# A change to a kernel

A Trainium2 kernel in raw Bass. Each change is traced through the code before it is run; then its result is given, and at the end why.

## The inputs

From the reference program:

~~~python
kernel_name = 'mk_flamingo_gated_d1_seqx_r8_79acd5'
~~~

The reference program's inputs, by name, type and shape:

~~~text
x: float32 [2, 512, 128]
ctx_1024: float32 [2, 154, 128]
g_xattn: float32 [1]
g_ffn: float32 [1]
L0_xattn_Wq: float32 [128, 128]
L0_xattn_Wk: float32 [128, 128]
L0_xattn_Wv: float32 [128, 128]
L0_xattn_Wo: float32 [128, 128]
L0_ffn_Wr: float32 [128, 8]
L0_ffn_W1: float32 [8, 128, 512]
L0_ffn_b1: float32 [8, 512]
L0_ffn_W2: float32 [8, 512, 128]
L0_ffn_b2: float32 [8, 128]
~~~

## The kernel

This version passes the check below. Parts that the changes do not touch are left out, as marked.

~~~python
from contextlib import ExitStack
import concourse.bass as bass
from concourse import mybir
F32 = mybir.dt.float32
F32R = mybir.dt.float32r
BF16 = mybir.dt.bfloat16
F16 = mybir.dt.float16
U32 = mybir.dt.uint32
ALU = mybir.AluOpType
ACT = mybir.ActivationFunctionType
AX = mybir.AxisListType
P = 128
B, S, D = 2, 512, 128
C = 154
H, HD = 16, 8
T = B * S
NT = T // P
QT = S // P
C1 = C - P
CP = P + 32
Q1 = S - P
E, F = 8, 512
FC = F // P
TOPK = 2
CAP = max(1, int(T * 1.25 / E))
SLOTS = TOPK * CAP
ST = -(-SLOTS // P)
LAST = SLOTS - (ST - 1) * P
ROW = 132
SCALE = float(HD) ** -0.5
NEG = -1e30
EPS = 1e-5
FAR = 8192.0
OW = HD + 1
NG = 4 * B
VW = 32
SPLIT_FIRST = 4
PRODUCTS = ((0, 0), (0, 1), (1, 0))
PARTS = 3
def groups_of_heads(qt):
    if qt == 0:
        return [(4 * n, 4, P) for n in range(4)]
    return [(0, 3, C), (3, 3, C), (6, 3, C), (9, 3, C), (12, 2, C), (14, 2, C)]
def build(nc, x, ctxT, gx, gf, wqT, wkT, wvT, woT, wr, w1, b1T, w2, b2T, out):
    with ExitStack() as stack:
        def sb(name, shape, dt=F32):
            return stack.enter_context(nc.sbuf_tensor(name, shape, dt))
        def psum(name, shape, dt=F32):
            return stack.enter_context(nc.psum_tensor(name, shape, dt))
        def sem(name):
            return stack.enter_context(nc.semaphore(name))
        slots = nc.dram_tensor("slots", (E * SLOTS, ROW), F32, kind="Internal").ap()
        results = nc.dram_tensor("results", (TOPK * T, D), F32, kind="Internal").ap()
        X = sb("X", [P, NT, D])
        CT = sb("CT", [P, B, P + 4 * 32])
        WQ, WK, WV, WO = (sb(n, [P, D]) for n in ("WQ", "WK", "WV", "WO"))
        WR = sb("WR", [P, E])
# ... lines 58 to 61 left out
        G = sb("G", [P, 2])
        zeros = sb("zeros", [P, D])
        slot0 = sb("slot0", [P, ROW])
        identf = sb("identf", [P, P])
        identb = sb("identb", [P, P], BF16)
        head_mask = sb("head_mask", [P, 4, 4])
        block_mask = sb("block_mask", [P, 4])
        minus_raw = sb("minus_raw", [P, 4, 2])
        minus_one = sb("minus_one", [P, 1])
# ... lines 71 to 74 left out
        fold = sb("fold", [P, 4, OW])
# ... lines 76 to 78 left out
        base = sb("base", [P, TOPK, E])
# ... lines 80 to 97 left out
        k_pack = w1_all[:, SPLIT_FIRST * 2 * F:SPLIT_FIRST * 2 * F + 4 * B * CP].rearrange(
            "p (i b k) -> p i b k", i=4, b=B)
        k1 = shared[:, B * H * C:B * H * C + B * 4 * P].rearrange("p (b i j k) -> p b i j k", b=B, i=4, j=4)
        vs = sb("vs", [P, 2 * B, H, PARTS, HD], BF16)
        v0 = sb("v0", [P, B, H, VW], BF16)
        v1 = sb("v1", [P, B, 4, 4, VW], BF16)
        top = sb("top", [P, B, QT, H])
        top2 = sb("top2", [P, QT, H, 4 * HD], BF16)
        p0_all = sb("p0_all", [P, 2 * 4 * S])
        p0 = p0_all[:, :].rearrange("p (t j q) -> p t j q", t=2, j=4)
        p1 = sb("p1", [P, 2, Q1])
        parts_all = sb("parts_all", [P, 2 * 2 * 4 * S], F16)
        p0_part = parts_all[:, :].rearrange("p (t w j q) -> p t w j q", t=2, w=2, j=4)
        pack_raw = parts_all[:, 0:2 * 2 * 2 * 4 * P].bitcast(F32).rearrange(
            "p (k w i j s d) -> p k w i j s d", k=2, w=2, i=4, j=4, s=4)
        w_late = p0_all[:, :].rearrange("p (e w f) -> p e w f", e=E - SPLIT_FIRST, w=2)
        p1_part = sb("p1_part", [P, 2, 2, Q1], F16)
        oT = sb("oT", [P, 2, S])
        v_rest = oT[:, :, :].rearrange("p w (b d) -> p w b d", b=2 * B)
        inv = sb("inv", [P, NG, QT, 4])
        attn = sb("attn", [P, QT, 4, 4, HD])
        attnT = CT[:, :, :].rearrange("p b k -> p (b k)")
# ... lines 120 to 144 left out
        def w1_whole(e):
            return W1[:, e % 2] if e < SPLIT_FIRST else w_late[:, e - SPLIT_FIRST, 0]
        def w2_whole(e):
            return W2[:, e % 2] if e < SPLIT_FIRST else w_late[:, e - SPLIT_FIRST, 1].rearrange(
                "p (c d) -> p c d", c=FC)
        def w2_part(e):
            return w2_low[:, e] if e < SPLIT_FIRST else w2_high[:, e - SPLIT_FIRST]
# ... lines 152 to 157 left out
        sc = psum("sc", [P, 4, 512])
        sc1 = psum("sc1", [P, 512])
        av = psum("av", [P, 512])
# ... lines 161 to 167 left out
        consts1, consts2, consts3 = sem("consts1"), sem("consts2"), sem("consts3")
        laid = sem("laid")
        vec_step = sem("vec_step")
        var_ready, rstd_ready, xn_ready = sem("var_ready"), sem("rstd_ready"), sem("xn_ready")
        kv_ps, kT_ready, v_copied, v_ready = (sem(n) for n in ("kv_ps", "kT_ready", "v_copied", "v_ready"))
        minus_ready, k_packed_ps, k_packed = sem("minus_ready"), sem("k_packed_ps"), sem("k_packed")
        q_packed_ps, q_packed = sem("q_packed_ps"), sem("q_packed")
        kT_split, kTr_first, kTr_ready, k_ready = sem("kT_split"), sem("kTr_first"), sem("kTr_ready"), sem("k_ready")
        xnT_ps, xnT_ready, q_ps, q_high, q_ready = (
            sem(n) for n in ("xnT_ps", "xnT_ready", "q_ps", "q_high", "q_ready"))
        turn_full, turn_free = sem("turn_full"), sem("turn_free")
        top_ready, pack_raw_ready, pack_ready = sem("top_ready"), sem("pack_raw_ready"), sem("pack_ready")
        sc_full, sc_free, pv_done = sem("sc_full"), sem("sc_free"), sem("pv_done")
        p_low, p1_low = sem("p_low"), sem("p1_low")
        oT_ready = sem("oT_ready")
        w_high, w_split, w_late_split = sem("w_high"), sem("w_split"), sem("w_late_split")
        fold_made = sem("fold_made")
        cleared, v_part, v_left = sem("cleared"), sem("v_part"), sem("v_left")
        gate_ready = sem("gate_ready")
        rows_ready = sem("rows_ready")
        onehot_ready, slot_ready = sem("onehot_ready"), sem("slot_ready")
# ... lines 189 to 203 left out
        blocks = ((0, QT), (QT, QT + 2), (QT + 2, NT))
        LATER = [(1, 0), (2, 0), (1, 1), (2, 1), (1, 2), (2, 2), (1, 3), (1, 4), (2, 3), (2, 4)]
        NPIECES = 4
        BESIDE = [(6, 0, 1), (7, 0, 2)]
        BEHIND = [(5, 0, 0), (7, 0, 3), (8, 0, 4)]
# ... lines 209 to 212 left out
        FIRST_HEADS = 6
        def maxima_beside(g, n):
            todo = maxima_todo[sum(shares[:g + 1]):sum(shares[:g + 2])]
            cut = (0, 1, 2, 3, None)
            return todo[cut[n]:cut[n + 1]]
# ... lines 218 to 225 left out
        def fold_use(g):
            return sum(t[0] != "pack" for t in turns[:turns.index(("fold", g)) + 1])
        block = stack.enter_context(nc.Block())
        @block.sync
        def _(sp):
# ... lines 231 to 240 left out
            sp.dma_start(G[:, 0:1], gx.partition_broadcast(P)).then_inc(small_in, 16)
            sp.dma_start(G[:, 1:2], gf.partition_broadcast(P)).then_inc(small_in, 16)
            sp.dma_start(WR[:, :], wr).then_inc(small_in, 16)
            sp.dma_start(B1[:, :, :], b1T).then_inc(small_in, 16)
            sp.dma_start(WO[:, :], woT).then_inc(wo_in, 16)
            sp.dma_start(B2[:, :], b2T).then_inc(wo_in, 16)
            for e in range(E):
                if 2 <= e < SPLIT_FIRST:
                    sp.wait_ge(w_split, e - 1)
                if e == SPLIT_FIRST:
                    sp.wait_ge(p_low, 2 * NG)
                sp.dma_start(w1_whole(e), w1[e]).then_inc(w_in[e], 16)
                sp.dma_start(w2_whole(e), w2[e].rearrange("(c p) d -> p c d", p=P)).then_inc(w_in[e], 16)
            sp.wait_ge(sent, 16 * NT * TOPK)
            for e in range(E):
                full = slots[e * SLOTS:e * SLOTS + (ST - 1) * P, :].rearrange("(n p) r -> p n r", p=P)
                sp.dma_start(xs[:, e, 0:ST - 1, :], full).then_inc(xs_in[e], 16)
                sp.dma_start(xs[0:LAST, e, ST - 1, :],
                             slots[e * SLOTS + (ST - 1) * P:(e + 1) * SLOTS, :]).then_inc(xs_in[e], 16)
# ... lines 260 to 270 left out
        def _(pool):
            steps = [0]
            def step(ins):
                steps[0] += 1
                ins.then_inc(pool_step, 1)
                pool.wait_ge(pool_step, steps[0])
# ... lines 277 to 293 left out
            def packing(dst, part_of):
                for pair, part in enumerate(part_of):
                    m = dst[:, part, :, :, pair, :]
                    last = pool.affine_select(out=m, in_=m, compare_op=ALU.not_equal, fill=1.0, base=0,
                                              pattern=[[-HD, 4], [-32, 4], [-1, HD]], channel_multiplier=1)
                return last
            def root(tiles, n):
                pool.wait_ge(var_ready, n)
                nc.gpsimd.tensor_tensor(rstd[:, slice(*tiles)], mean_var[:, slice(*tiles), 1],
                                        half[:, slice(*tiles)], ALU.pow).then_inc(rstd_ready, 1)
            step(pool.memset(mask_q[:, :, :], 0.0))
            pool.affine_select(out=mask_q[:, :, :], in_=mask_q[:, :, :], compare_op=ALU.is_ge, fill=NEG,
                               base=0, pattern=[[0, 4], [-1, P]], channel_multiplier=1)
            pool.tensor_copy(identb[:, :], identf[:, :]).then_inc(consts2, 1)
            root((0, QT), 1)
            pool.wait_ge(ctx_in, 32)
            for b in range(B):
                pool.tensor_copy(CT[:, b, CP:P + 4 * 32].rearrange("p (j k) -> p j k", k=32),
                                 CT[:, b, P:CP].unsqueeze(1).to_broadcast([P, 3, 32])).then_inc(ctx_rep, 1)
            pool.wait_ge(cleared, 1)
            packing(pack_raw[:, 0], [kp for kp, qp in PRODUCTS]).then_inc(pack_raw_ready, 1)
            packing(pack_raw[:, 1], [qp for kp, qp in PRODUCTS]).then_inc(pack_raw_ready, 1)
            root((QT, NT), 2)
            pool.wait_ge(cleared, 2)
            step(pool.memset(v0[:, :, :, PARTS * HD:PARTS * HD + 1], 1.0))
            for j in range(4):
                step(pool.memset(v1[32 * j:32 * j + C1, :, :, j, PARTS * HD:PARTS * HD + 1], 1.0))
            step(pool.memset(block_mask[:, :], 1.0))
            step(pool.affine_select(out=block_mask[:, :], in_=block_mask[:, :], compare_op=ALU.is_ge,
                                    fill=0.0, base=0, pattern=[[-32, 4]], channel_multiplier=1))
            step(pool.affine_select(out=block_mask[:, :], in_=block_mask[:, :], compare_op=ALU.is_ge,
                                    fill=0.0, base=31, pattern=[[32, 4]], channel_multiplier=-1))
            def keys_for_max(b, h0):
                pool.tensor_tensor(kTr[:, b, h0:H],
                                   kT_part[:, 0, b, 0:C].unsqueeze(1).to_broadcast([P, H - h0, C]),
                                   head_mask[:, :, :].rearrange("p i j -> p (i j)")[:, h0:H].unsqueeze(2)
                                   .to_broadcast([P, H - h0, C]), ALU.mult).then_inc(kTr_ready, 1)
# ... lines 331 to 336 left out
            for j in range(4):
                m = mask_k1[32 * j:32 * j + 32, :]
                step(pool.affine_select(out=m, in_=m, compare_op=ALU.is_ge, fill=NEG, base=0,
                                        pattern=[[1, 32]], channel_multiplier=-1))
            pool.memset(ones[:, :], 1.0).then_inc(consts3, 1)
            pool.wait_ge(k_packed, 4)
            for b in range(B):
                pool.wait_ge(v_part, b + 1)
                pool.tensor_tensor(v_rest[:, b].rearrange("p b (h d) -> p b h d", h=H),
                                   v_rest[:, 1 - b].rearrange("p b (h d) -> p b h d", h=H),
                                   vs[:, :, :, b, :], ALU.subtract).then_inc(v_left, 1)
                pool.tensor_tensor(k1[:, b], k_pack[:, :, b, P:CP].unsqueeze(2).to_broadcast([P, 4, 4, 32]),
                                   block_mask[:, :].unsqueeze(1).unsqueeze(3).to_broadcast([P, 4, 4, 32]),
                                   ALU.mult).then_inc(k_ready, 1)
            step(pool.memset(fold[:, :, :], 0.0))
            for part in range(PARTS + 1):
                cols = fold[:, :, 0:HD] if part < PARTS else fold[:, :, HD:OW]
                step(pool.affine_select(out=cols, in_=cols, compare_op=ALU.not_equal, fill=1.0,
                                        base=-HD * part, pattern=[[-32, 4], [-1, HD if part < PARTS else 1]],
                                        channel_multiplier=1))
            pool.memset(upto[:, :], 1.0).then_inc(fold_made, 1)
            keys_for_max(1, 0)
            pool.wait_ge(fold_made, 1)
# ... lines 360 to 369 left out
            pool.iota(rows[:, :, D], pattern=[[TOPK * P, NT]], base=0, channel_multiplier=TOPK,
                      allow_small_or_imprecise_dtypes=True).then_inc(consts3, 1)
            def split_weights(n):
                e = n // 2
                pool.wait_ge(w_in[e], 32)
                w, part = ((w1_whole(e), w1_part[:, e]), (w2_whole(e), w2_part(e)))[n % 2]
                step(pool.tensor_copy(part[:, 0], w))
                last = pool.tensor_tensor(part[:, 1], w, part[:, 0], ALU.subtract)
                if n % 2:
                    last.then_inc(w_split, 1)
            splits = [0]
            for g in range(NG):
                if g == 6:
                    root(blocks[0], 3)
                t = g % 2
                pool.wait_ge(sc_free, 3 * g + 3)
                if g >= 2:
                    pool.wait_ge(pv_done, g - 1)
                pool.tensor_tensor(p1_part[:, t, 1], p1[:, t], p1_part[:, t, 0], ALU.subtract).then_inc(p1_low, 1)
                while splits[0] < min(3 * (g + 1) // 2 + (g > 0), 2 * SPLIT_FIRST):
                    split_weights(splits[0])
                    splits[0] += 1
            pool.wait_ge(laid, 32)
            pool.wait_ge(consts3, 2)
            for k, (t0, t1) in enumerate(blocks):
                pool.wait_ge(slot_ready, k + 1)
# ... lines 396 to 413 left out
        def _(act):
# ... lines 415 to 418 left out
            def turned_rows(b):
                act.wait_ge(xnT_ps, b + 1)
                act.activation(xnT[:, b, :], sc[:, b, :], ACT.Copy).then_inc(xnT_ready, 1)
            def high_queries(b):
                act.wait_ge(q_ps, b + 1)
                act.activation(qT[:, 0, b, :], sc[:, 2 + b, :], ACT.Copy).then_inc(q_high, 1)
            def packing(n):
                act.wait_ge(pack_raw_ready, n + 1)
                act.activation((pack_k, pack_q)[n][:, :, :, :, :, :], pack_raw[:, n], ACT.Copy).then_inc(pack_ready, 1)
# ... lines 428 to 432 left out
                act.wait_ge(k_packed_ps, i + 1)
                act.activation(k_pack[:, i], (sc1, av)[i % 2][:, 0:B * CP].rearrange("p (b k) -> p b k", b=B),
                               ACT.Identity, bias=minus_one[:, :]).then_inc(k_packed, 1)
            def split_values(part):
                if part:
                    act.wait_ge(v_left, part)
                else:
                    act.wait_ge(v_copied, 1)
                act.activation(vs[:, :, :, part, :],
                               v_rest[:, (part + 1) % 2].rearrange("p b (h d) -> p b h d", h=H),
                               ACT.Copy).then_inc(v_part, 1)
            turned_rows(1)
            packing(1)
            act.wait_ge(kv_ps, 2)
            act.activation(v_rest[:, 1].rearrange("p b d -> p (b d)"), av[:, :],
                           ACT.Copy).then_inc(v_copied, 1)
            split_values(0)
            high_queries(1)
            def pack(g):
                act.wait_ge(q_packed_ps, g + 1)
                act.activation(q_pack[:, g % 4, g // 4, :], turn[turns.index(("pack", g)) % 2][:, :],
                               ACT.Copy).then_inc(q_packed, 1)
            act.wait_ge(k_packed, 4)
            pack(0)
            split_values(1)
            act.wait_ge(small_in, 64)
            act.activation(gate[:, :], G[:, :], ACT.Tanh).then_inc(gate_ready, 1)
            def high_weights(e):
                act.wait_ge(w_in[e], 32)
                act.activation(w1_part[:, e, 0], w1_whole(e), ACT.Copy)
                act.activation(w2_part(e)[:, 0], w2_whole(e), ACT.Copy).then_inc(w_high, 1)
            def copy_values(g):
                act.wait_ge(pv_done, g + 1)
                if g >= 2:
                    act.wait_ge(turn_full, fold_use(g - 2))
                act.activation(oT[:, g % 2, :], av[:, :], ACT.Copy).then_inc(oT_ready, 1)
            for g in range(NG):
                t = g % 2
                if g >= 2:
                    act.wait_ge(p_low, 2 * g - 2)
                    act.wait_ge(p1_low, g - 1)
                    act.wait_ge(pv_done, g - 1)
                for pair in range(2):
                    heads = slice(2 * pair, 2 * pair + 2)
                    act.wait_ge(sc_full, 3 * g + pair + 1)
                    act.activation(p0[:, t, heads, :], sc[:, heads, :], ACT.Exp, scale=SCALE)
                    act.activation(p0_part[:, t, 0, heads, :], sc[:, heads, :], ACT.Exp,
                                   scale=SCALE).then_inc(sc_free, 1)
                if g + 1 < NG:
                    pack(g + 1)
                act.wait_ge(sc_full, 3 * g + 3)
                act.activation(p1[:, t, :], sc1[:, 0:Q1], ACT.Exp, scale=SCALE)
                act.activation(p1_part[:, t, 0, :], sc1[:, 0:Q1], ACT.Exp, scale=SCALE).then_inc(sc_free, 1)
                if g == 0:
                    split_values(2)
                if g >= 1:
                    copy_values(g - 1)
            copy_values(NG - 1)
            for e in range(SPLIT_FIRST, E):
                high_weights(e)
            for k, (t0, t1) in enumerate(blocks):
                act.wait_ge(diff_ready, k + 1)
                act.activation(ediff[:, t0:t1], diff[:, t0:t1], ACT.Exp).then_inc(ediff_ready, 1)
            def high_rows(e):
                act.wait_ge(xsT_ps, e + 1)
                if e >= 2:
                    act.wait_ge(h_ps, FC * (e - 1))
                act.activation(xsT[:, e % 2, 0, :], turn[e % 2][:, 0:SLOTS], ACT.Copy).then_inc(xsT_high, 1)
            def add_bias(e):
                act.wait_ge(yT_ps, e + 1)
                if e >= 2:
                    act.wait_ge(y_ps, e - 1)
                act.activation(yT[:, e % 2, 0:SLOTS], (sc1, av)[e % 2][:, 0:SLOTS], ACT.Identity,
                               bias=B2[:, e:e + 1]).then_inc(yT_ready, 1)
# ... lines 507 to 531 left out
        def _(pe):
            uses, full = [0], [0]
            occupied = [None, None]
            def bank(reader=None):
                n = uses[0] % 2
                uses[0] += 1
                if occupied[n]:
                    pe.wait_ge(*occupied[n])
                if reader is None:
                    full[0] += 1
                    reader = (turn_free, full[0])
                occupied[n] = reader
                return turn[n]
# ... lines 545 to 547 left out
            def queries(b):
                pe.wait_ge(xnT_ready, b + 1)
                pe.matmul(sc[:, 2 + b, :], WQ[:, :], xnT[:, b, :], start=True, stop=True).then_inc(q_ps, 1)
            def turn_rows(b):
                pe.wait_ge(xn_ready, b + 1)
                for t in range(QT):
                    mm = pe.transpose(sc[:, b, t * P:t * P + P], xn[:, QT * b + t, :], identf[:, :])
                mm.then_inc(xnT_ps, 1)
# ... lines 556 to 567 left out
                                   kT_part[:, part].rearrange("p b k -> p (b k)"), start=(part == 0),
                                   stop=(part == 1))
                mm.then_inc(k_packed_ps, 1)
            def maxima(todo):
                for b, qt, h0, nh, keys in todo:
                    ps = bank()
                    o = ps[:, 0:nh * keys].rearrange("p (h k) -> p h k", h=nh)
                    mm = pe.matmul(o, qT[:, 0, b, qt * P:qt * P + P], kTr[:, b, h0:h0 + nh, 0:keys],
                                   start=True, stop=(qt >= 2), skip_group_check=True)
                    if qt == 0:
                        mm = pe.matmul(o, identb[:, :], mask_q[:, 0:nh, :], start=False, stop=True,
                                       skip_group_check=True)
                    if qt == 1:
                        mm = pe.matmul(o[:, :, P:C], identb[:, :], mask_q[:, 0:nh, 0:C1], start=False,
                                       stop=True, skip_group_check=True)
                    mm.then_inc(turn_full, 1)
            use_of = {}
            def pack_dims(b, i, ps):
                for part in range(2):
                    pe.matmul(ps, pack_q[:, part, i].rearrange("p j s d -> p (j s d)"), qT[:, part, b, :],
                              start=(part == 0), stop=False, skip_group_check=True)
            def pack_maxima(i, ps):
                for t in range(QT):
                    mm = pe.matmul(ps[:, t * P:t * P + P],
                                   top2[:, t, 4 * i:4 * i + 4, :].rearrange("p j s -> p (j s)"), identb[:, :],
                                   start=False, stop=True, skip_group_check=True)
                return mm
            def scores(g, pair):
                b, i = divmod(g, 4)
                pe.wait_ge(q_packed, g + 1)
                if g:
                    pe.wait_ge(sc_free, 3 * g - 2 + pair)
                for j in (2 * pair, 2 * pair + 1):
                    q = slice(32 * j, 32 * j + 32)
                    pe.matmul(sc[:, j, :], k_pack[q, i, b, 0:P], q_pack[q, i, b, :], start=True, stop=False,
                              skip_group_check=True)
                    mm = pe.matmul(sc[:, j, 0:P], identb[:, :], mask_k0[:, :], start=False, stop=True,
                                   skip_group_check=True)
                mm.then_inc(sc_full, 1)
            def last_scores(g):
                b, i = divmod(g, 4)
                if g:
                    pe.wait_ge(sc_free, 3 * g)
                pe.matmul(sc1[:, 0:Q1], k1[:, b, i].rearrange("p j k -> p (j k)"), q_pack[:, i, b, P:S],
                          start=True, stop=False, skip_group_check=True)
                pe.matmul(sc1[:, 0:32], identb[:, :], mask_k1[:, :], start=False, stop=True,
                          skip_group_check=True).then_inc(sc_full, 1)
            def values(g):
                b, i = divmod(g, 4)
                if g:
                    pe.wait_ge(oT_ready, g)
                for part in range(2):
                    if part == 0:
                        pe.wait_ge(sc_free, 3 * g + 3)
                    else:
                        pe.wait_ge(p_low, 2 * g + 2)
                    for j in range(4):
                        pe.matmul(av[32 * j:32 * j + VW, :], v0[:, b, 4 * j + i, :],
                                  p0_part[:, g % 2, part, j, :], start=(part == 0), stop=False,
                                  skip_group_check=True)
                pe.wait_ge(p1_low, g + 1)
                for part in range(2):
                    mm = pe.matmul(av[:, P:S], v1[:, b, i].rearrange("p j d -> p (j d)"),
                                   p1_part[:, g % 2, part, :], start=False, stop=(part == 1),
                                   skip_group_check=True)
                mm.then_inc(pv_done, 1)
            def fold_parts(g):
                pe.wait_ge(oT_ready, g + 1)
                pe.wait_ge(fold_made, 1)
                ps = bank()
                w = 4 * OW
                for t in range(QT):
                    mm = pe.matmul(ps[:, t * w:t * w + w], oT[:, g % 2, t * P:t * P + P],
                                   fold[:, :, :].rearrange("p j d -> p (j d)"), start=(t == 0), stop=True,
                                   skip_group_check=True)
                mm.then_inc(turn_full, 1)
                use_of["fold", g] = full[0]
# ... lines 645 to 648 left out
                    pe.wait_ge(turn_free, use_of["fold", tiles[0] // QT * 4 + 3])
# ... lines 650 to 686 left out
            def pack(g):
                b, i = divmod(g, 4)
                ps = bank((q_packed, g + 1))
                pack_dims(b, i, ps[:, :])
                pe.wait_ge(top_ready, g + 1)
                pack_maxima(i, ps).then_inc(q_packed_ps, 1)
            def project_values():
                pe.wait_ge(wv_in, 16)
                pe.wait_ge(ctx_rep, B)
                pe.wait_ge(k_packed, 4)
                for b in range(B):
                    pe.matmul(av[:, b * D:b * D + D], CT[:, b, 0:P], WV[:, :], start=(b == 0), stop=True,
                              skip_group_check=True)
                for b in range(B):
                    mm = pe.matmul(av[:, (B + b) * D:(B + b) * D + D], CT[:, b, P:P + 128], WV[:, :],
                                   start=False, stop=True, skip_group_check=True)
                mm.then_inc(kv_ps, 1)
# ... lines 704 to 717 left out
            for g in range(NG + 2):
# ... lines 719 to 735 left out
                    if when == g:
                        post(k, n)
                if g == 1:
                    pe.wait_ge(v_ready, 5 * B)
                if 1 <= g <= NG:
                    values(g - 1)
                if g + 1 < NG:
# ... lines 743 to 807 left out
        def _(dve):
            steps, uses, banks, norms = [0], [0], [0], [0]
            def step(ins):
                steps[0] += 1
                ins.then_inc(vec_step, 1)
                dve.wait_ge(vec_step, steps[0])
            def bank():
                uses[0] += 1
                dve.wait_ge(turn_full, uses[0])
                banks[0] += 1
                return turn[(banks[0] - 1) % 2]
            def pass_bank():
                banks[0] += 1
            def statistics(tiles, src):
                for t in range(*tiles):
                    last = dve.bn_stats(stats[:, t, :], src[:, t, :])
                step(last)
                for t in range(*tiles):
                    last = dve.bn_aggr(mean_var[:, t, :], stats[:, t, :])
                step(last)
                v = mean_var[:, slice(*tiles), 1]
                dve.tensor_scalar(v, v, EPS, None, ALU.add).then_inc(var_ready, 1)
            def layernorm(tiles, src, dst, ready):
                norms[0] += 1
                dve.wait_ge(rstd_ready, norms[0])
                for t in range(*tiles):
                    last = dve.tensor_scalar(dst[:, t, 0:D], src[:, t, :], mean_var[:, t, 0:1],
                                             rstd[:, t:t + 1], ALU.subtract, ALU.mult)
                last.then_inc(ready, 1)
            def maxima(todo):
                for b, qt, h0, nh, keys in todo:
                    ps = bank()
                    dve.tensor_reduce(top[:, b, qt, h0:h0 + nh],
                                      ps[:, 0:nh * keys].rearrange("p (h k) -> p h k", h=nh),
                                      AX.X, ALU.max).then_inc(turn_free, 1)
            def split_maxima(g):
                b, i = divmod(g, 4)
                dve.wait_ge(turn_free, uses[0])
                heads = slice(4 * i, 4 * i + 4)
                step(dve.tensor_copy(top2[:, :, heads, 3 * HD], top[:, b, :, heads]))
                dve.tensor_tensor(top2[:, :, heads, 3 * HD + 1], top[:, b, :, heads],
                                  top2[:, :, heads, 3 * HD], ALU.subtract).then_inc(top_ready, 1)
            def low_parts(g):
                t = g % 2
                if g >= 2:
                    dve.wait_ge(pv_done, g - 1)
                for pair in range(2):
                    dve.wait_ge(sc_free, 3 * g + pair + 1)
                    heads = slice(2 * pair, 2 * pair + 2)
                    dve.tensor_tensor(p0_part[:, t, 1, heads], p0[:, t, heads], p0_part[:, t, 0, heads],
                                      ALU.subtract).then_inc(p_low, 1)
            def normalise(g):
                ps = bank()[:, 0:QT * 4 * OW].rearrange("p (t j d) -> p t j d", t=QT, j=4)
                step(dve.reciprocal(inv[:, g], ps[:, :, :, HD]))
                dve.tensor_tensor(attn[:, :, g % 4], ps[:, :, :, 0:HD],
                                  inv[:, g].unsqueeze(3).to_broadcast([P, QT, 4, HD]),
                                  ALU.mult).then_inc(turn_free, 1)
            def copy_turned(dst, k):
                t0, t1 = blocks[k]
                ps = bank()
                dve.tensor_copy(dst[:, t0 % QT * P:t0 % QT * P + (t1 - t0) * P],
                                ps[:, 0:(t1 - t0) * P]).then_inc(turn_free, 1)
# ... lines 870 to 930 left out
            step(dve.tensor_copy(kT_part[:, 0], kT[:, :, :]))
            dve.tensor_tensor(kT_part[:, 1], kT[:, :, :], kT_part[:, 0], ALU.subtract).then_inc(kT_split, 1)
            dve.tensor_tensor(kTr[:, 0, 0:FIRST_HEADS],
                              kT_part[:, 0, 0, 0:C].unsqueeze(1).to_broadcast([P, FIRST_HEADS, C]),
                              head_mask[:, :, :].rearrange("p i j -> p (i j)")[:, 0:FIRST_HEADS].unsqueeze(2)
                              .to_broadcast([P, FIRST_HEADS, C]), ALU.mult).then_inc(kTr_first, 1)
            dve.wait_ge(x_in[1], 16)
            statistics((QT, NT), X)
            dve.memset(top2[:, :, :, :], 0.0).then_inc(cleared, 1)
            layernorm((QT, NT), X, xn, xn_ready)
            def place_values():
                dve.wait_ge(v_part, PARTS)
                dve.wait_ge(consts3, 1)
                for b in range(B):
                    dve.tensor_copy(v0[:, b, :, 0:PARTS * HD],
                                    vs[:, b].rearrange("p h s d -> p h (s d)")).then_inc(v_ready, 1)
                for b in range(B):
                    last_keys = vs[:, B + b].rearrange("p (j i) s d -> p i j (s d)", i=4)
                    for j in range(4):
                        q = slice(32 * j, 32 * j + C1)
                        dve.tensor_copy(v1[q, b, :, j, 0:PARTS * HD], last_keys[q, :, j, :]).then_inc(v_ready, 1)
            def low_queries(b):
                dve.wait_ge(q_high, b + 1)
                dve.tensor_tensor(qT[:, 1, b, :], sc[:, 2 + b, :], qT[:, 0, b, :],
                                  ALU.subtract).then_inc(q_ready, 1)
            low_queries(0)
            dve.wait_ge(cleared, 3)
            maxima(maxima_first)
            split_maxima(0)
            pass_bank()
            low_queries(1)
            def after(k, n):
                if n == 0:
                    copy_turned(attnT, k)
                if n == 1:
                    residual(k)
                if n == 2:
                    copy_turned(rowsT, k)
                if n == 3:
                    choose(k)
                if n == 4:
                    place(k)
            for g in range(NG + 2):
                for n in range(3):
                    maxima(maxima_beside(g, n))
                    if g == n == 1:
                        place_values()
                if g >= 2:
                    normalise(g - 2)
                if g + 1 < NG:
                    maxima(maxima_beside(g, 3))
                    split_maxima(g + 1)
                for when, k, n in BESIDE:
                    if when == g:
                        after(k, n)
                if g + 1 < NG:
                    pass_bank()
                if g < NG:
                    low_parts(g)
                if (g, 0, 1) in BESIDE:
                    layernorm(blocks[0], x1, rows, rows_ready)
                for when, k, n in BEHIND:
# ... lines 993 to 1004 left out
            def low_rows(e):
                dve.wait_ge(xsT_high, e + 1)
                dve.tensor_tensor(xsT[:, e % 2, 1, :], turn[e % 2][:, 0:SLOTS], xsT[:, e % 2, 0, :],
                                  ALU.subtract).then_inc(xsT_ready, 1)
# ... lines 1009 to 1059 left out
def kernel(x, ctx_1024, g_xattn, g_ffn, L0_xattn_Wq, L0_xattn_Wk, L0_xattn_Wv, L0_xattn_Wo,
# ... lines 1061 to 1082 left out
    for name, a in arrays.items():
        arrays[name] = a = np.ascontiguousarray(a)
        args.append(nc.dram_tensor(name, a.shape, mybir.dt.from_np(a.dtype), kind="ExternalInput").ap())
    out = nc.dram_tensor("out", (T, D), F32, kind="ExternalOutput").ap()
# ... lines 1087 to 1090 left out
~~~

## The check

Each version is built for the chip and then run in the instruction-level simulator with its race detector on. The run must end, and the outputs must be finite and agree with the reference within bounds. A version can fail by a data race, a semaphore race, a deadlock, NaN or inf, wrong values, a read of memory that it has not written, or a refusal by the build. The simulator fills memory that was never written with NaN and refuses most reads of bytes that still belong to an earlier tile. The race detector takes semaphore waits and drains, with what follows from them, as order. Queue order serves between TensorE's matmuls and transposes, except in the row-tile case below; on another engine it does not order a compute instruction's write after an earlier compute instruction's read, whatever the distance. It also counts as data races, when nothing orders them, two engines on one PSUM bank and 32-partition quadrant, reads included; two matmuls from different row tiles of one tiling mode into one bank and quadrant; and two Pool instructions in which different Q7 cores both read or both write the same 16 partitions, the cores being counted from each operand's start partition. A wait on an engine's compute instruction covers its earlier compute instructions. Most reads of SBUF or PSUM bytes last written under another tensor's name are refused, padding included.

## Change 1, to the kernel above

~~~diff
--- before.py
+++ after.py
@@ -36,7 +36,6 @@
 VW = 32
 SPLIT_FIRST = 4
 PRODUCTS = ((0, 0), (0, 1), (1, 0))
-PARTS = 3
 def groups_of_heads(qt):
     if qt == 0:
         return [(4 * n, 4, P) for n in range(4)]
@@ -64,6 +63,7 @@
         slot0 = sb("slot0", [P, ROW])
         identf = sb("identf", [P, P])
         identb = sb("identb", [P, P], BF16)
+        identr = sb("identr", [P, P], F32R)
         head_mask = sb("head_mask", [P, 4, 4])
         block_mask = sb("block_mask", [P, 4])
         minus_raw = sb("minus_raw", [P, 4, 2])
@@ -98,22 +98,17 @@
         k_pack = w1_all[:, SPLIT_FIRST * 2 * F:SPLIT_FIRST * 2 * F + 4 * B * CP].rearrange(
             "p (i b k) -> p i b k", i=4, b=B)
         k1 = shared[:, B * H * C:B * H * C + B * 4 * P].rearrange("p (b i j k) -> p b i j k", b=B, i=4, j=4)
-        vs = sb("vs", [P, 2 * B, H, PARTS, HD], BF16)
-        v0 = sb("v0", [P, B, H, VW], BF16)
-        v1 = sb("v1", [P, B, 4, 4, VW], BF16)
-        top = sb("top", [P, B, QT, H])
-        top2 = sb("top2", [P, QT, H, 4 * HD], BF16)
+        v0 = sb("v0", [P, B, H, VW])
+        v1 = sb("v1", [P, B, 4, 4, VW])
+        top = sb("top", [P, QT, H, 4 * HD], F32R)
         p0_all = sb("p0_all", [P, 2 * 4 * S])
         p0 = p0_all[:, :].rearrange("p (t j q) -> p t j q", t=2, j=4)
         p1 = sb("p1", [P, 2, Q1])
         parts_all = sb("parts_all", [P, 2 * 2 * 4 * S], F16)
-        p0_part = parts_all[:, :].rearrange("p (t w j q) -> p t w j q", t=2, w=2, j=4)
         pack_raw = parts_all[:, 0:2 * 2 * 2 * 4 * P].bitcast(F32).rearrange(
             "p (k w i j s d) -> p k w i j s d", k=2, w=2, i=4, j=4, s=4)
         w_late = p0_all[:, :].rearrange("p (e w f) -> p e w f", e=E - SPLIT_FIRST, w=2)
-        p1_part = sb("p1_part", [P, 2, 2, Q1], F16)
         oT = sb("oT", [P, 2, S])
-        v_rest = oT[:, :, :].rearrange("p w (b d) -> p w b d", b=2 * B)
         inv = sb("inv", [P, NG, QT, 4])
         attn = sb("attn", [P, QT, 4, 4, HD])
         attnT = CT[:, :, :].rearrange("p b k -> p (b k)")
@@ -169,20 +164,19 @@
         laid = sem("laid")
         vec_step = sem("vec_step")
         var_ready, rstd_ready, xn_ready = sem("var_ready"), sem("rstd_ready"), sem("xn_ready")
-        kv_ps, kT_ready, v_copied, v_ready = (sem(n) for n in ("kv_ps", "kT_ready", "v_copied", "v_ready"))
+        kv_ps, kT_ready, v_ready = (sem(n) for n in ("kv_ps", "kT_ready", "v_ready"))
         minus_ready, k_packed_ps, k_packed = sem("minus_ready"), sem("k_packed_ps"), sem("k_packed")
         q_packed_ps, q_packed = sem("q_packed_ps"), sem("q_packed")
         kT_split, kTr_first, kTr_ready, k_ready = sem("kT_split"), sem("kTr_first"), sem("kTr_ready"), sem("k_ready")
         xnT_ps, xnT_ready, q_ps, q_high, q_ready = (
             sem(n) for n in ("xnT_ps", "xnT_ready", "q_ps", "q_high", "q_ready"))
         turn_full, turn_free = sem("turn_full"), sem("turn_free")
-        top_ready, pack_raw_ready, pack_ready = sem("top_ready"), sem("pack_raw_ready"), sem("pack_ready")
+        pack_raw_ready, pack_ready = sem("pack_raw_ready"), sem("pack_ready")
         sc_full, sc_free, pv_done = sem("sc_full"), sem("sc_free"), sem("pv_done")
-        p_low, p1_low = sem("p_low"), sem("p1_low")
         oT_ready = sem("oT_ready")
         w_high, w_split, w_late_split = sem("w_high"), sem("w_split"), sem("w_late_split")
         fold_made = sem("fold_made")
-        cleared, v_part, v_left = sem("cleared"), sem("v_part"), sem("v_left")
+        cleared, ones_set = sem("cleared"), sem("ones_set")
         gate_ready = sem("gate_ready")
         rows_ready = sem("rows_ready")
         onehot_ready, slot_ready = sem("onehot_ready"), sem("slot_ready")
@@ -248,7 +242,7 @@
                 if 2 <= e < SPLIT_FIRST:
                     sp.wait_ge(w_split, e - 1)
                 if e == SPLIT_FIRST:
-                    sp.wait_ge(p_low, 2 * NG)
+                    sp.wait_ge(pv_done, NG)
                 sp.dma_start(w1_whole(e), w1[e]).then_inc(w_in[e], 16)
                 sp.dma_start(w2_whole(e), w2[e].rearrange("(c p) d -> p c d", p=P)).then_inc(w_in[e], 16)
             sp.wait_ge(sent, 16 * NT * TOPK)
@@ -304,6 +298,7 @@
             step(pool.memset(mask_q[:, :, :], 0.0))
             pool.affine_select(out=mask_q[:, :, :], in_=mask_q[:, :, :], compare_op=ALU.is_ge, fill=NEG,
                                base=0, pattern=[[0, 4], [-1, P]], channel_multiplier=1)
+            pool.tensor_copy(identr[:, :], identf[:, :])
             pool.tensor_copy(identb[:, :], identf[:, :]).then_inc(consts2, 1)
             root((0, QT), 1)
             pool.wait_ge(ctx_in, 32)
@@ -315,9 +310,9 @@
             packing(pack_raw[:, 1], [qp for kp, qp in PRODUCTS]).then_inc(pack_raw_ready, 1)
             root((QT, NT), 2)
             pool.wait_ge(cleared, 2)
-            step(pool.memset(v0[:, :, :, PARTS * HD:PARTS * HD + 1], 1.0))
+            pool.memset(v0[:, :, :, HD:HD + 1], 1.0).then_inc(ones_set, 1)
             for j in range(4):
-                step(pool.memset(v1[32 * j:32 * j + C1, :, :, j, PARTS * HD:PARTS * HD + 1], 1.0))
+                pool.memset(v1[32 * j:32 * j + C1, :, :, j, HD:HD + 1], 1.0).then_inc(ones_set, 1)
             step(pool.memset(block_mask[:, :], 1.0))
             step(pool.affine_select(out=block_mask[:, :], in_=block_mask[:, :], compare_op=ALU.is_ge,
                                     fill=0.0, base=0, pattern=[[-32, 4]], channel_multiplier=1))
@@ -341,19 +336,12 @@
             pool.memset(ones[:, :], 1.0).then_inc(consts3, 1)
             pool.wait_ge(k_packed, 4)
             for b in range(B):
-                pool.wait_ge(v_part, b + 1)
-                pool.tensor_tensor(v_rest[:, b].rearrange("p b (h d) -> p b h d", h=H),
-                                   v_rest[:, 1 - b].rearrange("p b (h d) -> p b h d", h=H),
-                                   vs[:, :, :, b, :], ALU.subtract).then_inc(v_left, 1)
                 pool.tensor_tensor(k1[:, b], k_pack[:, :, b, P:CP].unsqueeze(2).to_broadcast([P, 4, 4, 32]),
                                    block_mask[:, :].unsqueeze(1).unsqueeze(3).to_broadcast([P, 4, 4, 32]),
                                    ALU.mult).then_inc(k_ready, 1)
             step(pool.memset(fold[:, :, :], 0.0))
-            for part in range(PARTS + 1):
-                cols = fold[:, :, 0:HD] if part < PARTS else fold[:, :, HD:OW]
-                step(pool.affine_select(out=cols, in_=cols, compare_op=ALU.not_equal, fill=1.0,
-                                        base=-HD * part, pattern=[[-32, 4], [-1, HD if part < PARTS else 1]],
-                                        channel_multiplier=1))
+            step(pool.affine_select(out=fold[:, :, :], in_=fold[:, :, :], compare_op=ALU.not_equal, fill=1.0,
+                                    base=0, pattern=[[-32, 4], [-1, OW]], channel_multiplier=1))
             pool.memset(upto[:, :], 1.0).then_inc(fold_made, 1)
             keys_for_max(1, 0)
             pool.wait_ge(fold_made, 1)
@@ -377,18 +365,9 @@
                 last = pool.tensor_tensor(part[:, 1], w, part[:, 0], ALU.subtract)
                 if n % 2:
                     last.then_inc(w_split, 1)
-            splits = [0]
-            for g in range(NG):
-                if g == 6:
-                    root(blocks[0], 3)
-                t = g % 2
-                pool.wait_ge(sc_free, 3 * g + 3)
-                if g >= 2:
-                    pool.wait_ge(pv_done, g - 1)
-                pool.tensor_tensor(p1_part[:, t, 1], p1[:, t], p1_part[:, t, 0], ALU.subtract).then_inc(p1_low, 1)
-                while splits[0] < min(3 * (g + 1) // 2 + (g > 0), 2 * SPLIT_FIRST):
-                    split_weights(splits[0])
-                    splits[0] += 1
+            for n in range(2 * SPLIT_FIRST):
+                split_weights(n)
+            root(blocks[0], 3)
             pool.wait_ge(laid, 32)
             pool.wait_ge(consts3, 2)
             for k, (t0, t1) in enumerate(blocks):
@@ -433,20 +412,19 @@
                 act.wait_ge(k_packed_ps, i + 1)
                 act.activation(k_pack[:, i], (sc1, av)[i % 2][:, 0:B * CP].rearrange("p (b k) -> p b k", b=B),
                                ACT.Identity, bias=minus_one[:, :]).then_inc(k_packed, 1)
-            def split_values(part):
-                if part:
-                    act.wait_ge(v_left, part)
-                else:
-                    act.wait_ge(v_copied, 1)
-                act.activation(vs[:, :, :, part, :],
-                               v_rest[:, (part + 1) % 2].rearrange("p b (h d) -> p b h d", h=H),
-                               ACT.Copy).then_inc(v_part, 1)
+            def place_values():
+                act.wait_ge(kv_ps, 2)
+                act.wait_ge(cleared, 2)
+                act.activation(v0[:, :, :, 0:HD],
+                               av[:, 0:B * D].rearrange("p (b h d) -> p b h d", b=B, h=H),
+                               ACT.Copy).then_inc(v_ready, 1)
+                for j in range(4):
+                    q = slice(32 * j, 32 * j + C1)
+                    last_keys = av[q, B * D:2 * B * D].rearrange("p (b j i d) -> p b j i d", b=B, j=4, i=4)
+                    act.activation(v1[q, :, :, j, 0:HD], last_keys[:, :, j], ACT.Copy).then_inc(v_ready, 1)
             turned_rows(1)
             packing(1)
-            act.wait_ge(kv_ps, 2)
-            act.activation(v_rest[:, 1].rearrange("p b d -> p (b d)"), av[:, :],
-                           ACT.Copy).then_inc(v_copied, 1)
-            split_values(0)
+            place_values()
             high_queries(1)
             def pack(g):
                 act.wait_ge(q_packed_ps, g + 1)
@@ -454,7 +432,6 @@
                                ACT.Copy).then_inc(q_packed, 1)
             act.wait_ge(k_packed, 4)
             pack(0)
-            split_values(1)
             act.wait_ge(small_in, 64)
             act.activation(gate[:, :], G[:, :], ACT.Tanh).then_inc(gate_ready, 1)
             def high_weights(e):
@@ -469,22 +446,16 @@
             for g in range(NG):
                 t = g % 2
                 if g >= 2:
-                    act.wait_ge(p_low, 2 * g - 2)
-                    act.wait_ge(p1_low, g - 1)
                     act.wait_ge(pv_done, g - 1)
                 for pair in range(2):
                     heads = slice(2 * pair, 2 * pair + 2)
                     act.wait_ge(sc_full, 3 * g + pair + 1)
-                    act.activation(p0[:, t, heads, :], sc[:, heads, :], ACT.Exp, scale=SCALE)
-                    act.activation(p0_part[:, t, 0, heads, :], sc[:, heads, :], ACT.Exp,
+                    act.activation(p0[:, t, heads, :], sc[:, heads, :], ACT.Exp,
                                    scale=SCALE).then_inc(sc_free, 1)
                 if g + 1 < NG:
                     pack(g + 1)
                 act.wait_ge(sc_full, 3 * g + 3)
-                act.activation(p1[:, t, :], sc1[:, 0:Q1], ACT.Exp, scale=SCALE)
-                act.activation(p1_part[:, t, 0, :], sc1[:, 0:Q1], ACT.Exp, scale=SCALE).then_inc(sc_free, 1)
-                if g == 0:
-                    split_values(2)
+                act.activation(p1[:, t, :], sc1[:, 0:Q1], ACT.Exp, scale=SCALE).then_inc(sc_free, 1)
                 if g >= 1:
                     copy_values(g - 1)
             copy_values(NG - 1)
@@ -568,9 +539,13 @@
                                    kT_part[:, part].rearrange("p b k -> p (b k)"), start=(part == 0),
                                    stop=(part == 1))
                 mm.then_inc(k_packed_ps, 1)
+            use_of = {}
             def maxima(todo):
                 for b, qt, h0, nh, keys in todo:
                     ps = bank()
+                    use_of["maxima", 4 * b + h0 // 4] = full[0]
+                    if h0 % 4 + nh > 4:
+                        use_of["maxima", 4 * b + h0 // 4 + 1] = full[0]
                     o = ps[:, 0:nh * keys].rearrange("p (h k) -> p h k", h=nh)
                     mm = pe.matmul(o, qT[:, 0, b, qt * P:qt * P + P], kTr[:, b, h0:h0 + nh, 0:keys],
                                    start=True, stop=(qt >= 2), skip_group_check=True)
@@ -581,7 +556,6 @@
                         mm = pe.matmul(o[:, :, P:C], identb[:, :], mask_q[:, 0:nh, 0:C1], start=False,
                                        stop=True, skip_group_check=True)
                     mm.then_inc(turn_full, 1)
-            use_of = {}
             def pack_dims(b, i, ps):
                 for part in range(2):
                     pe.matmul(ps, pack_q[:, part, i].rearrange("p j s d -> p (j s d)"), qT[:, part, b, :],
@@ -589,7 +563,7 @@
             def pack_maxima(i, ps):
                 for t in range(QT):
                     mm = pe.matmul(ps[:, t * P:t * P + P],
-                                   top2[:, t, 4 * i:4 * i + 4, :].rearrange("p j s -> p (j s)"), identb[:, :],
+                                   top[:, t, 4 * i:4 * i + 4, :].rearrange("p j s -> p (j s)"), identr[:, :],
                                    start=False, stop=True, skip_group_check=True)
                 return mm
             def scores(g, pair):
@@ -597,10 +571,12 @@
                 pe.wait_ge(q_packed, g + 1)
                 if g:
                     pe.wait_ge(sc_free, 3 * g - 2 + pair)
-                for j in (2 * pair, 2 * pair + 1):
+                heads = (2 * pair, 2 * pair + 1)
+                for j in heads:
                     q = slice(32 * j, 32 * j + 32)
                     pe.matmul(sc[:, j, :], k_pack[q, i, b, 0:P], q_pack[q, i, b, :], start=True, stop=False,
                               skip_group_check=True)
+                for j in heads:
                     mm = pe.matmul(sc[:, j, 0:P], identb[:, :], mask_k0[:, :], start=False, stop=True,
                                    skip_group_check=True)
                 mm.then_inc(sc_full, 1)
@@ -616,21 +592,12 @@
                 b, i = divmod(g, 4)
                 if g:
                     pe.wait_ge(oT_ready, g)
-                for part in range(2):
-                    if part == 0:
-                        pe.wait_ge(sc_free, 3 * g + 3)
-                    else:
-                        pe.wait_ge(p_low, 2 * g + 2)
-                    for j in range(4):
-                        pe.matmul(av[32 * j:32 * j + VW, :], v0[:, b, 4 * j + i, :],
-                                  p0_part[:, g % 2, part, j, :], start=(part == 0), stop=False,
-                                  skip_group_check=True)
-                pe.wait_ge(p1_low, g + 1)
-                for part in range(2):
-                    mm = pe.matmul(av[:, P:S], v1[:, b, i].rearrange("p j d -> p (j d)"),
-                                   p1_part[:, g % 2, part, :], start=False, stop=(part == 1),
-                                   skip_group_check=True)
-                mm.then_inc(pv_done, 1)
+                pe.wait_ge(sc_free, 3 * g + 3)
+                for j in range(4):
+                    pe.matmul(av[32 * j:32 * j + VW, :], v0[:, b, 4 * j + i, :], p0[:, g % 2, j, :],
+                              start=True, stop=False, skip_group_check=True)
+                pe.matmul(av[:, P:S], v1[:, b, i].rearrange("p j d -> p (j d)"), p1[:, g % 2, :],
+                          start=False, stop=True, skip_group_check=True).then_inc(pv_done, 1)
             def fold_parts(g):
                 pe.wait_ge(oT_ready, g + 1)
                 pe.wait_ge(fold_made, 1)
@@ -688,7 +655,7 @@
                 b, i = divmod(g, 4)
                 ps = bank((q_packed, g + 1))
                 pack_dims(b, i, ps[:, :])
-                pe.wait_ge(top_ready, g + 1)
+                pe.wait_ge(turn_free, use_of["maxima", g])
                 pack_maxima(i, ps).then_inc(q_packed_ps, 1)
             def project_values():
                 pe.wait_ge(wv_in, 16)
@@ -736,7 +703,8 @@
                     if when == g:
                         post(k, n)
                 if g == 1:
-                    pe.wait_ge(v_ready, 5 * B)
+                    pe.wait_ge(v_ready, 5)
+                    pe.wait_ge(ones_set, 5)
                 if 1 <= g <= NG:
                     values(g - 1)
                 if g + 1 < NG:
@@ -837,25 +805,9 @@
             def maxima(todo):
                 for b, qt, h0, nh, keys in todo:
                     ps = bank()
-                    dve.tensor_reduce(top[:, b, qt, h0:h0 + nh],
+                    dve.tensor_reduce(top[:, qt, h0:h0 + nh, 3 * HD],
                                       ps[:, 0:nh * keys].rearrange("p (h k) -> p h k", h=nh),
                                       AX.X, ALU.max).then_inc(turn_free, 1)
-            def split_maxima(g):
-                b, i = divmod(g, 4)
-                dve.wait_ge(turn_free, uses[0])
-                heads = slice(4 * i, 4 * i + 4)
-                step(dve.tensor_copy(top2[:, :, heads, 3 * HD], top[:, b, :, heads]))
-                dve.tensor_tensor(top2[:, :, heads, 3 * HD + 1], top[:, b, :, heads],
-                                  top2[:, :, heads, 3 * HD], ALU.subtract).then_inc(top_ready, 1)
-            def low_parts(g):
-                t = g % 2
-                if g >= 2:
-                    dve.wait_ge(pv_done, g - 1)
-                for pair in range(2):
-                    dve.wait_ge(sc_free, 3 * g + pair + 1)
-                    heads = slice(2 * pair, 2 * pair + 2)
-                    dve.tensor_tensor(p0_part[:, t, 1, heads], p0[:, t, heads], p0_part[:, t, 0, heads],
-                                      ALU.subtract).then_inc(p_low, 1)
             def normalise(g):
                 ps = bank()[:, 0:QT * 4 * OW].rearrange("p (t j d) -> p t j d", t=QT, j=4)
                 step(dve.reciprocal(inv[:, g], ps[:, :, :, HD]))
@@ -936,19 +888,8 @@
                               .to_broadcast([P, FIRST_HEADS, C]), ALU.mult).then_inc(kTr_first, 1)
             dve.wait_ge(x_in[1], 16)
             statistics((QT, NT), X)
-            dve.memset(top2[:, :, :, :], 0.0).then_inc(cleared, 1)
+            dve.memset(top[:, :, :, :].bitcast(F32), 0.0).then_inc(cleared, 1)
             layernorm((QT, NT), X, xn, xn_ready)
-            def place_values():
-                dve.wait_ge(v_part, PARTS)
-                dve.wait_ge(consts3, 1)
-                for b in range(B):
-                    dve.tensor_copy(v0[:, b, :, 0:PARTS * HD],
-                                    vs[:, b].rearrange("p h s d -> p h (s d)")).then_inc(v_ready, 1)
-                for b in range(B):
-                    last_keys = vs[:, B + b].rearrange("p (j i) s d -> p i j (s d)", i=4)
-                    for j in range(4):
-                        q = slice(32 * j, 32 * j + C1)
-                        dve.tensor_copy(v1[q, b, :, j, 0:PARTS * HD], last_keys[q, :, j, :]).then_inc(v_ready, 1)
             def low_queries(b):
                 dve.wait_ge(q_high, b + 1)
                 dve.tensor_tensor(qT[:, 1, b, :], sc[:, 2 + b, :], qT[:, 0, b, :],
@@ -956,7 +897,6 @@
             low_queries(0)
             dve.wait_ge(cleared, 3)
             maxima(maxima_first)
-            split_maxima(0)
             pass_bank()
             low_queries(1)
             def after(k, n):
@@ -973,20 +913,15 @@
             for g in range(NG + 2):
                 for n in range(3):
                     maxima(maxima_beside(g, n))
-                    if g == n == 1:
-                        place_values()
                 if g >= 2:
                     normalise(g - 2)
                 if g + 1 < NG:
                     maxima(maxima_beside(g, 3))
-                    split_maxima(g + 1)
                 for when, k, n in BESIDE:
                     if when == g:
                         after(k, n)
                 if g + 1 < NG:
                     pass_bank()
-                if g < NG:
-                    low_parts(g)
                 if (g, 0, 1) in BESIDE:
                     layernorm(blocks[0], x1, rows, rows_ready)
                 for when, k, n in BEHIND:
~~~

### Trace

1. Hunks in order.
- `PARTS` goes. `identr` is added (F32R).
- `vs`, `top2`, `p0_part`, `p1_part` and `v_rest` go. `v0` and `v1` become fp32. `top` becomes F32R `[P, QT, H, 32]` with no batch axis.
- Semaphores `v_copied`, `top_ready`, `p_low`, `p1_low`, `v_part` and `v_left` go; `ones_set` is new.
- SP waits `pv_done >= NG` before the `w_late` loads into `p0_all`.
- Pool copies `identf` to `identr`, sets the ones column at `HD` without `step`, builds `fold` with one select, then runs all `split_weights` followed by `root(blocks[0], 3)`.
- ACT gains `place_values` (`av` to `v0`, `v1`) and does one Exp per score bank.
- PE gains `use_of["maxima", ...]`, runs `pack_maxima` on `top` and `identr`, reorders `scores`, runs `values` in fp32, and waits `v_ready >= 5` and `ones_set >= 5`.
- DVE reduces into `top[:, qt, h, 24]`, clears `top` through an F32 view, and loses `split_maxima`, `low_parts` and `place_values`.

2. `identr`. The copy has no increment, but the next Pool copy does `.then_inc(consts2, 1)`, and a wait on it covers the earlier one. PE must already hold that wait to read `identb` in `maxima`, ahead of `pack_maxima`. Both copies use partitions 0 to 127, so each core reads its own 16 partitions.

3. Ones column. Five memsets follow `pool.wait_ge(cleared, 2)` with no `step` between them. Can two Q7 cores write the same 16 partitions?
- The `v0` memset touches only `v0`.
- The `v1` memsets cover partitions 0–25, 32–57, 64–89 and 96–121, pairwise disjoint, at different `j`.
- The removed steps also ordered these writes before later Pool work; `step(pool.memset(block_mask...))` follows directly and covers them.
- The j=3 memset and the `block_mask` memset overlap in partitions 96–121 with different cores, but write different tensors. The rule as worded names partitions, so a small doubt stays.
- `ones_set` has one producer and is waited only at its total of 5.

4. ACT `place_values`. It waits `kv_ps >= 2` for `av` and `cleared >= 2` for the clear of `v0` and `v1`. It writes columns 0:8 while Pool writes column 8, so the bytes are disjoint.
- Shapes: `av[q, 256:512]` is b=2, j=4, i=4, d=8, which is 256. `last_keys[:, :, j]` is `[26, 2, 4, 8]`, as is `v1[q, :, :, j, 0:HD]`. The head is 4j+i, matching the old `(j i)` split and `v0[:, b, 4 * j + i, :]`.
- The 1+4 increments give 5, the value PE waits for before `values(0)` overwrites `av`.
- The memsets that clear `v0` and `v1` are left out. They increment `cleared` in a count that `dve.wait_ge(cleared, 3)` puts at 3 after the `top` memset.

5. `scores`. For g=0, pair=0 the order becomes: j=0 into bank `sc[:, 0]` (row tile 0), j=1 into `sc[:, 1]` (row tile 32), then two full-array mask matmuls. The two row tiles write different banks. The mask matmul belongs to another tiling mode, so queue order serves. Each `start=True` clears only its own bank, and the masks still accumulate. `sc_full` rides on the last matmul, one increment per pair as before.

6. `values` and `p0`. `sc_free` still gains 3 per g. `values(g)` waits 3g+3: 3 for g=0, 24 for g=7. ACT overwrites `p0[:, t]` for g≥2 only after `pv_done >= g - 1`, which is `values(g-2)`, the last reader. The four `start=True` matmuls write separate quadrants of `av`; the `v1` matmul then accumulates on columns 128:512. SP's `pv_done >= 8` follows every read of `p0` and, through `sc_free`, every Exp write. The `w_late` loads are ordered.

7. `fold`. The select fills 1.0 where p − 32j − d = 0 for d in 0..8. Row 32j+8 of `oT` is the sum from the ones column and lands in column `HD`, which `normalise` inverts. The layout agrees.

8. Pool's removed loop took with it `sc_free`, `pv_done` and `p1_low` waits. Does any split now run too early?
- `k_pack` lies in `w1_all` from offset `SPLIT_FIRST * 2 * F` = 4096, the place of experts 4 and up. Splits 0..7 cover e=0..3, elements 0..4095 if `w1_part` is `(e w f)`.
- In the old loop g=0 ran one split and g=1 up to four, after `sc_free >= 3` and 6. By then `pack_raw` and early scratch were dead. Now split 0 has only `w_in[0]` and Pool's earlier waits (`k_packed >= 4`). The definitions of `w1_part`, `w2_low` and `shared` are left out; no printed line shows an alias with live data.
- Progress: `w_split` ≥1 and ≥2 release SP for e=2 and 3. `root(blocks[0], 3)` comes after split 7, and nothing before it waits on attention, so no cycle forms.

9. `use_of["maxima", g]`. For qt≥1 the groups give keys: (0,3) 0; (3,3) 0 and 1; (6,3) 1 and 2; (9,3) 2; (12,2) 3; (14,2) 3. For qt=0, (4n,4) gives n. Every group that touches heads 4i..4i+3 updates key i, so the key holds the latest `full[0]` issued. `turn_free` is incremented by DVE in order and is the count `bank` already uses. With the old `split_maxima(g + 1)` requiring all maxima of those heads before `pack(g+1)`, the read after write closes at `pe.wait_ge(turn_free, use_of["maxima", g])`.

10. `top` without a batch axis. The reduces of b=1 write the same bytes as those of b=0. Can b=1 overwrite head h before `pack(i)` of b=0 has read it?
- Ordering: a reduce waits `turn_full`, incremented by a PE matmul, which covers earlier PE instructions. Any pack issued before that matmul is complete, and any later pack waits on `turn_free` for key g.
- The danger is a b=1 group issued before the pack of b=0 for its heads. `pack(4)` needs b=1 heads 0–3, which through (3,3) also writes heads 4 and 5; these belong to `pack(1)`, three trips earlier. For `pack(5)`, (6,3) writes head 8, read by `pack(2)`. Each overwrite is needed at least three trips after its reader.
- How far ahead the maxima run depends on `maxima_todo` and `shares`, which are left out. `keys_for_max(1, 0)` comes late on Pool.
- Values: a rounded maximum is one constant per query and head and cancels in the ratio. Column 25, formerly the low part, now stays 0 from the memset.

11. Operand types. `top` and `identr` are both F32R in one matmul; the `values` matmuls are fp32 on both sides with K=128, M=32. The DVE reduce and the Pool copy write F32R directly, while the memset goes through `.bitcast(F32)` under the same tensor name `top`. On whether a builder demands rounded producers for F32R, or allows these outputs, the Trainium skill does not say. It does note that float32r matmuls force col_grp 0xf, harmless for M=128.

12. Space. Freed per partition: `vs` 3072, `top2` 4096, old `top` 512, `p1_part` 3072, total 10752 bytes. Added: `top` 8192, `v0` +2048, `v1` +2048, `identr` 512, total 12800. Net growth is 2048 bytes.

13. Weighing. No printed line gives a certain fault. The possible ones, by order of meeting: a build refusal over F32R operands, the unstepped Pool memsets, an early split onto an unseen alias, and the shared `top`. The riskiest new access is `pack_maxima` reading `top`, closed by `pe.wait_ge(turn_free, use_of["maxima", g])` and by `turn_full` on the overwrite side. The forecast is a pass.

Verdict before the run: it passes the check (chance of passing: 62 in 100).

### Result

The version failed with a data race.

~~~text
RaceCondition: Serialization hazard (Pool instruction with Q7 core 2 writing SBUF partitions 32-47 then Pool instruction with Q7 core 0 writing SBUF partitions 32-47): the earlier instruction is Pool instruction #31 and engine Pool is only synchronized with Pool instructions through #21 when the current instruction issues; two Q7 cores both reading, or both writing, the same 16 SBUF partitions at the same time can corrupt data and hang the Pool engine (seen on trn2 hardware). Make the Pool engine wait for the earlier instruction's completion before it issues the current one.
Earlier instruction:
I-175 :  PL Memset wait:S[cleared]>=2 out=[dt.float32@v0_set+8:[[1024, 128], [32, 32]]] mode=Const constant=1065353216  update:S[ones_set]++1
Current instruction:
I-177 :  PL Memset out=[dt.float32@v1_set+32808:[[1024, 26], [128, 8]]] mode=Const constant=1065353216  update:S[ones_set]++1
~~~

## Trying a fix

The message sets I-175, the `v0` ones memset on 128 partitions, against I-177, the `v1` memset for j=1 on 26 partitions. Offset 32808 is 32 * 1024 + 40, so I-177 starts at partition 32. Cores count from the start partition: core 2 writes partitions 32-47 in I-175, core 0 in I-177. Different tensors do not matter. The change replaced `step` by a bare `.then_inc(ones_set, 1)`; Pool is synchronized only through #21, not #31. Starts 64 and 96 repeat the conflict, and the `block_mask` memset, starting at 0, conflicts with the `v1` memsets for j=1 to 3. Pool must wait after `v0` and again after the `v1` loop. The four `v1` memsets cover disjoint partitions. `identr` and `identb` both start at 0, so that pair is sound.

~~~diff
--- before.py
+++ after.py
@@ -312,6 +312,8 @@
             pool.wait_ge(cleared, 2)
             pool.memset(v0[:, :, :, HD:HD + 1], 1.0).then_inc(ones_set, 1)
+            pool.wait_ge(ones_set, 1)
             for j in range(4):
                 pool.memset(v1[32 * j:32 * j + C1, :, :, j, HD:HD + 1], 1.0).then_inc(ones_set, 1)
+            pool.wait_ge(ones_set, 5)
             step(pool.memset(block_mask[:, :], 1.0))
             step(pool.affine_select(out=block_mask[:, :], in_=block_mask[:, :], compare_op=ALU.is_ge,
~~~

The wait at 1 completes the `v0` memset before any `v1` memset issues, and the wait at 5 completes all five before `block_mask`. The four later increments follow the first wait, so the count is safe; the PE still waits for 5. No space is added. The remaining risk is a hidden second fault: an early weight split onto an alias in left-out lines, or the shared `top`. A pass is more likely than not. Chance of passing: 73 in 100.

The patched version passed the check.

The pass confirms that the two waits on `ones_set` satisfy the check; the patched version was not run on a chip. The patch cures the fault with real completion order. It gives up the overlap of the `v0` memset with the `v1` memsets, j=0 included although that pair shares its core mapping, while the four `v1` memsets stay free of waits between them. Neither wait was tested alone.

## Why change 1 failed

What decides is which cores touch which partitions, counted from each operand's start. The Trainium skill, GPSIMD Engine Reference, confirms that consecutive Pool instructions are no barrier between cores. Before the change, `step(...)` made Pool wait on `pool_step` after each memset. The message says that such overlap can corrupt data and hang Pool, seen on trn2; this kernel was not run on a chip.

The trace in hindsight. Step 3 asked the right question and closed it on the wrong test: "The `v0` memset touches only `v0`." It took the hazard to be per tensor, while the stated rule names partitions and cores only. It did see the same pattern between j=3 and `block_mask`, but called it "a small doubt", and step 13 ranked it as merely possible. Step 13's "No printed line gives a certain fault" is false, since the printed memsets and the stated rule give this one. Step 3's claim that `step(pool.memset(block_mask...))` "covers them" is false for that memset itself, since the wait follows its issue; the patched version closes this with `pool.wait_ge(ones_set, 5)`.

Step 8's "g=1 up to four" holds only as a running total: g=1 ran three more, four in all. Step 8 also lists `p1_low` among the waits that Pool's loop lost, but that loop only incremented `p1_low`; the waits that went with it were on `sc_free` and `pv_done`. Step 11 gives M=32 for the `values` matmuls, but the `v1` one has M=128. Step 1's "one Exp per score bank" is wrong for `sc`, where each Exp covers the two banks of a pair.

The F32R operands, the early splits and the shared `top` are unchanged in the patched version, so none of those doubts was a fault under this check.

To carry over. When a change removes the completion wait between Pool instructions, list each operand's start partition and span: two writes (or two reads) in which different Q7 cores, counted from each start, touch the same 16 partitions need a wait between them, even on different tensors.
